# A change to a kernel

A Trainium2 kernel in raw Bass. Each change is traced through the code before it is run; then its result is given, and at the end why.

## The inputs

From the reference program:

~~~python
kernel_name = 'mk_vit_tower_d1_tok_img512_r4_fbbe28'
~~~

The reference program's inputs, by name, type and shape:

~~~text
x: float32 [8, 1, 128, 128]
L0_tok_W1_w: float32 [128, 256]
L0_tok_W1_b: float32 [128]
L0_tok_W1_sw: float32 [128, 256]
L0_tok_W1_sb: float32 [128]
L0_tok_W2_w: float32 [128, 256]
L0_tok_W2_b: float32 [128]
L0_tok_W2_sw: float32 [128, 256]
L0_tok_W2_sb: float32 [128]
L0_tok_W3_w: float32 [128, 128]
L0_tok_W3_b: float32 [128]
L0_tok_eps_in1: float32 [256]
L0_tok_eps_out1: float32 [128]
L0_tok_eps_in2: float32 [256]
L0_tok_eps_out2: float32 [128]
L0_attn_Wqkv: float32 [384, 128]
L0_attn_bqkv: float32 [384]
L0_attn_Wproj: float32 [128, 128]
L0_attn_bproj: float32 [128]
L0_ffn_ln_g: float32 [128]
L0_ffn_ln_b: float32 [128]
L0_ffn_wg_group: float32 [128, 4]
L0_ffn_wg_inner: float32 [4, 128, 8]
L0_ffn_W1: float32 [4, 8, 128, 512]
L0_ffn_b1: float32 [4, 8, 512]
L0_ffn_W2: float32 [4, 8, 512, 128]
L0_ffn_b2: float32 [4, 8, 128]
L0_ffn_gln_g: float32 [4, 128]
L0_ffn_gln_b: float32 [4, 128]
~~~

## The kernel

This version passes the check below. Parts that the changes do not touch are left out, as marked.

~~~python
from contextlib import ExitStack
import numpy as np
import concourse.bass as bass
from concourse import mybir
F32 = mybir.dt.float32
F16 = mybir.dt.float16
ALU = mybir.AluOpType
ACT = mybir.ActivationFunctionType
AX = mybir.AxisListType
P = 128
IMG, PIX, PATCH = 8, 128, 16
SIDE = PIX // PATCH
L = SIDE * SIDE
N = IMG * L
NC = N // P
FEAT = PATCH * PATCH
KF = FEAT // P
D = 128
HEADS = 8
HD = D // HEADS
G, E, H = 4, 8, 512
HC = H // P
SETS = G + 1
EPS = 1e-5
TINY = 2.0 ** -60
B2_AT, W_AT = HC, 8
WCOLS = W_AT + 2 * H
WSPLIT = 4
AHEAD = 2
STEPS = E * HC
LAG = 6
OUT_LAG = 2
RING = 8
ACT_HIGH = (0, 2)
BACK_STEP = 11
Y_ROOT_STEP = 18
MASKS, DVE_MASKS = HEADS // 2, 3
UNITS = 2 * HEADS // MASKS
EARLY = 5
GATES_STEP = 8
SEED_STEP = 12
LOGITS_STEP = 1
GAP_STEP = 4
WARM = (11, 15, 17, 3, 15, 6)
PT_BANK = [6, 7, 0, 1]
ATTN_BANK, SUM_BANK = [2, 4], [3, 5]
PROJ_BANK = [6, 0, 7, 1]
H0_BANK = [4, 5, 0, 1]
def columns(parts):
    at, where = 0, {}
    for name, width in parts:
        where[name] = slice(at, at + width)
        at += width
    return where, at
TOK_PARTS = [("noise_in", KF * 2), ("noise_out", 2), ("noise_row", 2 * D), ("b", 2), ("sb", 2), ("w", KF * 2 * D),
             ("sw", KF * 2 * D)]
MID_PARTS = [("w3T", D), ("b3", D), ("pe", D), ("ident", D), ("wqkvT", 6 * D), ("bqkv", 4), ("bv_cols", P),
             ("cos", L), ("sin", L), ("headmask", HEADS // 2), ("parmask", D), ("wprojT", D), ("bproj", D)]
FFN_PARTS = [("wg", G), ("wgi", G * E), ("ln_g", 1), ("ln_b", 1), ("order", E), ("gln_g", G * D), ("gln_b", D)]
TOK_AT, TOK_W = columns(TOK_PARTS)
MID_AT, MID_W = columns(MID_PARTS)
FFN_AT, FFN_W = columns(FFN_PARTS)
def vit_tower(nc, tok_in, x_in, mid_in, ffn_in, experts, out):
    ctx = ExitStack()
    with ctx:
        def sb(name, shape, dt=F32):
            return ctx.enter_context(nc.sbuf_tensor(name, shape, dt))
        def sem(name):
            return ctx.enter_context(nc.semaphore(name))
        bank = [ctx.enter_context(nc.psum_tensor(f"bank{i}", [P, 512], F32)) for i in range(8)]
        gates_dram = nc.dram_tensor("gates_t", [G * E, N], F32)
        tok = sb("tok", [P, TOK_W])
        patches = sb("patches", [P, KF, N])
        mid = sb("mid", [P, MID_W])
        ffn = sb("ffn", [P, FFN_W])
        def tk(name):
            return tok[:, TOK_AT[name]]
        def md(name):
            return mid[:, MID_AT[name]]
        def ff(name):
            return ffn[:, FFN_AT[name]]
        NOISE = KF * 2 + 2 + 2 * D
        noise_abs = sb("noise_abs", [P, NOISE])
        noise_log = sb("noise_log", [P, NOISE])
        noise_f = sb("noise_f", [P, NOISE])
        w_noise = sb("w_noise", [P, KF * 2 * D])
        w_noisy = sb("w_noisy", [P, KF * 2 * D])
        b_noisy = sb("b_noisy", [P, 2])
        gate_in = sb("gate_in", [P, N])
        gate_cap = sb("gate_cap", [P, N])
        gate_u = sb("gate_u", [P, N])
        gate_n = sb("gate_n", [P, N])
        gate_in_inner = sb("gate_in_inner", [P, N])
        ln_bias = sb("ln_bias", [P, 2])
        warm = sb("warm", [P, N], F16)
        gate_r = sb("gate_r", [P, N])
        gated = sb("gated", [P, N])
        pe_b3 = sb("pe_b3", [P, D])
        h0 = sb("h0", [P, NC, D])
        h0_bproj = sb("h0_bproj", [P, NC, D])
        stats = sb("stats", [P, NC, 6])
        mv = sb("mv", [P, NC, 2])
        small = sb("small", [P, 8, NC])
        xhat = sb("xhat", [P, NC, D])
        xhatT = sb("xhatT", [P, N])
        rot_a = sb("rot_a", [P, 2, N])
        rot_b = sb("rot_b", [P, 2, N])
        qkT = sb("qkT", [P, 2, N])
        iw_rows = sb("iw_rows", [P, E, N])
        k_heads = iw_rows[:].rearrange("p e n -> p (e n)")[:, 0:IMG * MASKS * L].rearrange("p (b h k) -> p b h k", b=IMG, h=MASKS)
        v_heads = sb("v_heads", [P, IMG, D])
        row_max = sb("row_max", [P, NC, HEADS])
        shifted = sb("shifted", [P, NC, HEADS * L])
        probs_both = sb("probs_both", [P, 2, NC, HEADS * L])
        probs, probsT = probs_both[:, 0], probs_both[:, 1]
        h_lo_store = sb("h_lo_store", [P, NC, N])
        sum_log, sum_inv = gate_u, gate_r
        attnT = sb("attnT", [P, N])
        h1 = sb("h1", [P, NC, D])
        zhat = sb("zhat", [P, NC, D])
        zhatT = sb("zhatT", [P, N])
        zT = sb("zT", [P, N])
        wgi_hi = sb("wgi_hi", [P, G * E], F16)
        wgi_lo = sb("wgi_lo", [P, G * E], F16)
        z_hi = sb("z_hi", [P, N], F16)
        z_lo = sb("z_lo", [P, N], F16)
        logits = sb("logits", [P, NC, SETS, E])
        rest = sb("rest", [P, NC, SETS, E])
        equal = sb("equal", [P, NC, SETS, E])
        key = sb("key", [P, NC, SETS, E])
        first = sb("first", [P, NC, SETS, E])
        second = sb("second", [P, NC, SETS, E])
        gates = sb("gates", [P, NC, SETS, E])
        top = sb("top", [P, 8, NC * SETS])
        gatesT = sb("gatesT", [SETS * E, N])
        out_acc = sb("out_acc", [P, NC, D])
        w_stage = sb("w_stage", [P, E, WCOLS])
        minus_b1 = sb("minus_b1", [P, E, HC])
        w_hi = sb("w_hi", [P, WSPLIT, 2 * H], F16)
        w_lo = sb("w_lo", [P, WSPLIT, 2 * H], F16)
        relu = probs_both[:].rearrange("p t c n -> p (t c) n")
        h_hi = shifted[:].rearrange("p c n -> p (c n)").bitcast(F16).rearrange("p (t c n) -> p t c n", t=2, c=HC)
        h_lo = h_lo_store[:].rearrange("p c n -> p (c n)").bitcast(F16).rearrange("p (t c n) -> p t c n", t=2, c=HC)
        o_gated = sb("o_gated", [P, 2, N])
        moe_accT = sb("moe_accT", [P, N])
        moe_sumT = sb("moe_sumT", [P, N])
        y_stats = sb("y_stats", [P, NC, 6])
        y_mv = sb("y_mv", [P, NC, 2])
        y_small = sb("y_small", [P, 6, NC])
        y_gain = sb("y_gain", [P, NC, D])
        x_landed, noise_landed = [sem("x_landed0"), sem("x_landed1")], sem("noise_landed")
        pe_b3_ready = sem("pe_b3_ready")
        tok_landed, mid_landed, ffn_landed = sem("tok_landed"), sem("mid_landed"), sem("ffn_landed")
        w_landed = [sem(f"w_landed{i}") for i in range(E)]
        iw_landed = [sem(f"iw_landed{i}") for i in range(E)]
        gates_stored, out_stored = sem("gates_stored"), sem("out_stored")
        dve_chain, act_chain, pool_chain = sem("dve_chain"), sem("act_chain"), sem("pool_chain")
        noise_ready, noise_root = sem("noise_ready"), sem("noise_root")
        weights_noisy = sem("weights_noisy")
        gate_mm, inner_mm = sem("gate_mm"), sem("inner_mm")
        cap_ready, u_ready = sem("cap_ready"), sem("u_ready")
        gate_copied, n_ready, m_ready = sem("gate_copied"), sem("n_ready"), sem("m_ready")
        denom_inverse, mn_ready = sem("denom_inverse"), sem("mn_ready")
        constants_set = sem("constants_set")
        gated_ready, h0_mm, h0_ready = sem("gated_ready"), sem("h0_mm"), sem("h0_ready")
        h0b_ready, h1_ready = sem("h0b_ready"), sem("h1_ready")
        var_ready, root_ready = sem("var_ready"), sem("root_ready")
        xhat_ready, xhatT_mm, xhatT_ready = sem("xhat_ready"), sem("xhatT_mm"), sem("xhatT_ready")
        qk_mm, v_mm = sem("qk_mm"), sem("v_mm")
        rot_ready, q_ready, k_ready = sem("rot_ready"), sem("q_ready"), sem("k_ready")
        k_heads_dve, k_heads_act, v_ready = sem("k_heads_dve"), sem("k_heads_act"), sem("v_ready")
        scores_mm, shifted_ready, probs_ready = sem("scores_mm"), sem("shifted_ready"), sem("probs_ready")
        sums_mm, sums_inverse = sem("sums_mm"), sem("sums_inverse")
        probsT_mm, probsT_ready = sem("probsT_mm"), sem("probsT_ready")
        attn_mm, attn_ready, proj_mm = sem("attn_mm"), sem("attn_ready"), sem("proj_mm")
        out_seeded = sem("out_seeded")
        zhatT_ready = sem("zhatT_ready")
        wgi_hi_ready, wgi_lo_ready = sem("wgi_hi_ready"), sem("wgi_lo_ready")
        zhat_ready, zT_mm, zT_ready = sem("zhat_ready"), sem("zT_mm"), sem("zT_ready")
        z_hi_ready, z_lo_ready = sem("z_hi_ready"), sem("z_lo_ready")
        logits_mm, gap_ready, gap_exp = sem("logits_mm"), sem("gap_ready"), sem("gap_exp")
        gates_ready, gatesT_mm, gatesT_ready = sem("gates_ready"), sem("gatesT_mm"), sem("gatesT_ready")
        seed_out_mm = sem("seed_out_mm")
        w_hi_ready, w_lo_ready, minus_b1_ready = sem("w_hi_ready"), sem("w_lo_ready"), sem("minus_b1_ready")
        up_done, relu_done = sem("up_done"), sem("relu_done")
        act_hi_done = sem("act_hi_done")
        hi_done, split_done, down_done = sem("hi_done"), sem("split_done"), sem("down_done")
        o_gated_ready, o_summed = sem("o_gated_ready"), sem("o_summed")
        yT_mm, y_var_ready, y_root_ready, yT_read = sem("yT_mm"), sem("y_var_ready"), sem("y_root_ready"), sem("yT_read")
        out_ready, last_gated = sem("out_ready"), sem("last_gated")
        held = sem("held")
        ident = md("ident")
        def half_cols(half):
            return slice(half * N // 2, (half + 1) * N // 2)
        block = ctx.enter_context(nc.Block())
        def wide(ap, shape):
            return ap.to_broadcast(shape)
        def reuse(eng, signal, count):
            if not isinstance(count, int) or count > 0:
                eng.wait_ge(signal, count)
        def from_psum(g, s):
            return s % HC in ACT_HIGH and not (isinstance(g, int) and s < EARLY)
        def high_made(eng, g, s):
            e, c = divmod(s, HC)
            others = [x for x in range(HC) if x not in ACT_HIGH]
            if c in ACT_HIGH:
                eng.wait_ge(act_hi_done, g * (E * len(ACT_HIGH)) + (e * len(ACT_HIGH) + ACT_HIGH.index(c) + 1))
            else:
                eng.wait_ge(hi_done, g * (E * len(others)) + (e * len(others) + others.index(c) + 1))
        @block.sync
        def _(sync):
            first = TOK_AT["w"].start
            sync.dma_start(tok[:, 0:first], tok_in[:, 0:first]).then_inc(noise_landed, 16)
# ... lines 214 to 216 left out
            sync.dma_start(mid[:], mid_in).then_inc(mid_landed, 16)
            sync.dma_start(w_stage[:, 0, :], experts[0]).then_inc(w_landed[0], 16)
            sync.dma_start(ffn[:], ffn_in).then_inc(ffn_landed, 16)
            for e in range(1, E):
                sync.dma_start(w_stage[:, e, :], experts[e]).then_inc(w_landed[e], 16)
            sync.wait_ge(gatesT_ready, 1)
            sync.dma_start(gates_dram[:, :], gatesT[0:G * E, :]).then_inc(gates_stored, 16)
# ... lines 224 to 226 left out
            with sync.Fori(1, G) as g:
                for e in range(E):
# ... lines 229 to 231 left out
                    sync.sem_inc(held, 1)
                    sync.dma_start(w_stage[:, e, :], experts[bass.ds(expert, 1), :, :].squeeze(0)).then_inc(w_landed[e], 16)
                    sync.dma_start(iw_rows[:, e, :], gates_dram[bass.ds(expert, 1), :].to_broadcast([P, N])).then_inc(iw_landed[e], 16)
            for e in range(AHEAD):
                sync.wait_ge(w_lo_ready, (G - 1) * E + e + 1)
                sync.wait_ge(relu_done, (G - 1) * STEPS + HC * (e + 1))
                sync.dma_start(w_stage[:, e, 0:HC], experts[e, :, 0:HC]).then_inc(w_landed[e], 16)
            for half in range(2):
                sync.wait_ge(out_ready, 2 * half + 2)
# ... lines 241 to 243 left out
        def _(pe):
            def keep_warm(n, spare):
                for _ in range(n):
                    nc.tensor.matmul(bank[spare][:], warm[:, 0:P], warm[:], start=True, stop=True)
# ... lines 248 to 328 left out
            def gate_logits():
                pe.wait_ge(wgi_lo_ready, 1)
                for c in range(NC):
                    cols = slice(c * P, (c + 1) * P)
                    dst = bank[6][:, 128 + c * G * E:128 + (c + 1) * G * E]
                    nc.tensor.matmul(dst, z_hi[:, cols], wgi_hi[:], start=True, stop=False)
                    nc.tensor.matmul(dst, z_lo[:, cols], wgi_hi[:], start=False, stop=False)
                    nc.tensor.matmul(dst, z_hi[:, cols], wgi_lo[:], start=False, stop=True)
                pe.wait_ge(zhatT_ready, 2)
                for c in range(NC):
                    mm = nc.tensor.matmul(bank[6][:, c * G:(c + 1) * G], zhatT[:, c * P:(c + 1) * P], ff("wg"), start=True, stop=True)
                mm.then_inc(logits_mm, 1)
            def up(g, s):
                e, c = divmod(s, HC)
                if c == 0:
                    pe.wait_ge(w_hi_ready, g * E + (e + 1))
                    pe.wait_ge(w_lo_ready, g * E + (e + 1))
                reuse(pe, split_done if from_psum(g, s - HC) else relu_done, g * STEPS + (s + 1 - HC))
                cols = slice(c * P, (c + 1) * P)
                nc.tensor.matmul(bank[c][:], w_hi[:, e % WSPLIT, cols], z_hi[:], start=True, stop=False)
                nc.tensor.matmul(bank[c][:], w_hi[:, e % WSPLIT, cols], z_lo[:], start=False, stop=False)
                nc.tensor.matmul(bank[c][:], w_lo[:, e % WSPLIT, cols], z_hi[:], start=False, stop=True).then_inc(up_done, 1)
            def down(g, s):
                e, c = divmod(s, HC)
                pe.wait_ge(split_done, g * STEPS + (s + 1))
                if c == 0:
                    reuse(pe, o_gated_ready, g * E + (e - 1))
                cols = slice(H + c * D, H + (c + 1) * D)
                o = bank[4 + e % 2]
                nc.tensor.matmul(o[:], w_hi[:, e % WSPLIT, cols], h_hi[:, e % 2, c, :], start=(c == 0), stop=False)
                nc.tensor.matmul(o[:], w_hi[:, e % WSPLIT, cols], h_lo[:, e % 2, c, :], start=False, stop=False)
                nc.tensor.matmul(o[:], w_lo[:, e % WSPLIT, cols], h_hi[:, e % 2, c, :], start=False, stop=(c == HC - 1)).then_inc(down_done, 1)
            def back(g):
                pe.wait_ge(o_summed, g * E)
                for c in range(NC):
                    nc.tensor.transpose(bank[6][:, c * P:(c + 1) * P], moe_sumT[:, c * P:(c + 1) * P], ident).then_inc(yT_mm, 1)
            def back_last(part):
                for c in range(NC):
                    cols = slice(c * P, (c + 1) * P)
                    if part == 0:
                        if c == 0:
                            pe.wait_ge(o_summed, G * E - 2)
                            pe.wait_ge(relu_done, G * STEPS)
                        nc.tensor.matmul(bank[c][:, 0:P], moe_accT[:, cols], ident, start=True, stop=False)
                    if part == 1:
                        if c == 0:
                            pe.wait_ge(o_gated_ready, G * E - 1)
                        nc.tensor.matmul(bank[c][:, 0:P], o_gated[:, (E - 2) % 2, cols], ident, start=False, stop=False)
                    if part == 2:
                        pe.wait_ge(last_gated, c + 1)
                        nc.tensor.matmul(bank[c][:, 0:P], o_gated[:, (E - 1) % 2, cols], ident, start=False, stop=True).then_inc(yT_mm, 1)
            def gates_turn():
                pe.wait_ge(gates_ready, 1)
                for c in range(NC):
                    mm = nc.tensor.transpose(bank[7][0:SETS * E, c * P:(c + 1) * P], gates[:, c].rearrange("p s e -> p (s e)"), ident)
                mm.then_inc(gatesT_mm, 1)
            def out_bias():
                pe.wait_ge(gatesT_ready, 1)
                for c in range(NC):
                    mm = nc.tensor.matmul(bank[7][:, c * P:(c + 1) * P], gatesT[:, c * P:(c + 1) * P],
                                          ffn[0:SETS * E, FFN_AT["gln_b"]], start=True, stop=True)
                mm.then_inc(seed_out_mm, 1)
            def group(g):
                for s in range(STEPS):
                    if isinstance(g, int):
                        if s == 0:
                            pe.wait_ge(z_hi_ready, 2)
                            pe.wait_ge(z_lo_ready, 2)
                        up(g, s)
                        if s == LOGITS_STEP:
                            gate_logits()
                        if s >= LAG:
                            down(g, s - LAG)
                        if s == GATES_STEP:
                            gates_turn()
                        if s == SEED_STEP:
                            out_bias()
                    else:
                        up(g, s)
                        down(g, s - LAG)
                        if s == BACK_STEP:
                            back(g)
            group(0)
            with pe.Fori(1, G) as g:
                group(g)
            for s in range(-LAG, 0):
                down(G, s)
                if s == -2:
                    back_last(0)
            back_last(1)
            back_last(2)
        @block.scalar
        def _(act):
            chain = [0]
            def link(ins):
                chain[0] += 1
                ins.then_inc(act_chain, 1)
                act.wait_ge(act_chain, chain[0])
            def root(src, tmp, dst, ready):
                link(nc.scalar.activation(tmp, src, ACT.Ln))
                nc.scalar.activation(dst, tmp, ACT.Exp, scale=-0.5).then_inc(ready, 1)
            def split_hi(e):
                nc.scalar.activation(minus_b1[:, e, :], w_stage[:, e, 0:HC], ACT.Copy, scale=-1.0).then_inc(minus_b1_ready, 1)
                nc.scalar.activation(w_hi[:, e % WSPLIT, :], w_stage[:, e, W_AT:], ACT.Copy).then_inc(w_hi_ready, 1)
            act.preload_act_table_set("natural_log_exp_and_others")
            act.wait_ge(constants_set, 1)
            act.wait_ge(noise_ready, 1)
            link(nc.scalar.activation(noise_log[:], noise_abs[:], ACT.Ln, bias=ln_bias[:, 0:1]))
            nc.scalar.activation(noise_abs[:], noise_log[:], ACT.Exp, scale=-0.5).then_inc(noise_root, 1)
            def gate_exp(half):
                act.wait_ge(cap_ready, half + 1)
                nc.scalar.activation(gate_u[:, half_cols(half)], gate_cap[:, half_cols(half)], ACT.Exp).then_inc(u_ready, 1)
            def gate_copy(half):
                nc.scalar.activation(gate_in[:, half_cols(half)], bank[half][:, 0:N // 2], ACT.Identity, bias=b_noisy[:, 0:1]).then_inc(gate_copied, 1)
            def denominator(half):
                act.wait_ge(n_ready, half + 1)
                link(nc.scalar.activation(gate_cap[:, half_cols(half)], gate_n[:, half_cols(half)], ACT.Ln, bias=ln_bias[:, 1:2]))
                nc.scalar.activation(gate_r[:, half_cols(half)], gate_cap[:, half_cols(half)], ACT.Exp, scale=-1.0).then_inc(denom_inverse, 1)
            gate_exp(0)
            gate_copy(0)
            gate_exp(1)
            gate_copy(1)
            denominator(0)
            denominator(1)
            for e in range(2):
                act.wait_ge(w_landed[e], 16)
                split_hi(e)
            act.wait_ge(ffn_landed, 16)
            nc.scalar.activation(wgi_hi[:], ff("wgi"), ACT.Copy).then_inc(wgi_hi_ready, 1)
            act.wait_ge(var_ready, 1)
            root(small[:, 0, :], small[:, 1, :], small[:, 2, :], root_ready)
            for half in range(2):
                act.wait_ge(xhatT_mm, 2 * half + 2)
                nc.scalar.activation(xhatT[:, half_cols(half)], bank[6 + half][:, half_cols(half)], ACT.Copy).then_inc(xhatT_ready, 1)
            for e in range(2, WSPLIT):
                act.wait_ge(w_landed[e], 16)
                split_hi(e)
            act.wait_ge(k_ready, 1)
            for h in range(DVE_MASKS, MASKS):
                nc.scalar.activation(k_heads[:, :, h, :], qkT[:, 1, :].rearrange("p (b l) -> p b l", b=IMG), ACT.Copy,
                                     scale=mid[:, MID_AT["headmask"].start + h:MID_AT["headmask"].start + h + 1]).then_inc(k_heads_act, 1)
            for i in range(2):
                act.wait_ge(v_mm, i + 1)
                nc.scalar.activation(v_heads[:, 4 * i:4 * i + 4, :], bank[i][:].rearrange("p (b d) -> p b d", b=4), ACT.Copy).then_inc(v_ready, 1)
            def turned_out(c):
                act.wait_ge(probsT_mm, c + 1)
                nc.scalar.activation(probsT[:, c, :], bank[PT_BANK[c]][:], ACT.Copy).then_inc(probsT_ready, 1)
            def inverse_sums(half):
                cols = slice(half * N // 2, (half + 1) * N // 2)
                act.wait_ge(sums_mm, 2 * half + 2)
                link(nc.scalar.activation(sum_log[:, cols], bank[SUM_BANK[half]][:, cols], ACT.Ln))
                nc.scalar.activation(sum_inv[:, cols], sum_log[:, cols], ACT.Exp, scale=-1.0).then_inc(sums_inverse, 1)
            for c in range(NC):
                act.wait_ge(shifted_ready, c + 1)
                nc.scalar.activation(probs[:, c, :], shifted[:, c, :], ACT.Exp, scale=float(HD) ** -0.5).then_inc(probs_ready, 1)
                if c >= 1:
                    turned_out(c - 1)
            turned_out(NC - 1)
            inverse_sums(0)
            inverse_sums(1)
            act.wait_ge(var_ready, 3)
            root(small[:, 0:2, :], small[:, 2:4, :], small[:, 4:6, :], root_ready)
            for half in range(2):
                act.wait_ge(zT_ready, half + 1)
                nc.scalar.activation(z_hi[:, half_cols(half)], zT[:, half_cols(half)], ACT.Copy).then_inc(z_hi_ready, 1)
            for half in range(2):
                nc.scalar.activation(zhatT[:, half_cols(half)], bank[4 + half][:, half_cols(half)], ACT.Copy).then_inc(zhatT_ready, 1)
            def y_root(g):
                act.wait_ge(y_var_ready, g)
                if isinstance(g, int):
                    act.wait_ge(y_var_ready, g)
                nc.scalar.activation(y_small[:, 1, :], y_small[:, 0, :], ACT.Ln).then_inc(y_root_ready, 1)
                act.wait_ge(y_root_ready, 2 * g - 1)
                nc.scalar.activation(y_small[:, 2, :], y_small[:, 1, :], ACT.Exp, scale=-0.5).then_inc(y_root_ready, 1)
            def group(g):
                for s in range(STEPS):
                    e, c = divmod(s, HC)
                    if isinstance(g, int) and s == GATES_STEP + 1:
                        act.wait_ge(gatesT_mm, 1)
                        nc.scalar.activation(gatesT[:], bank[7][0:SETS * E, :], ACT.Copy).then_inc(gatesT_ready, 1)
                    if c == HC - 1 and (not isinstance(g, int) or e + AHEAD >= WSPLIT):
                        n = e + AHEAD
                        act.wait_ge(w_landed[n % E], g * 16 + 16 * (1 + n // E))
                        reuse(act, down_done, g * STEPS + HC * (n - WSPLIT + 1))
                        split_hi(n % E)
                    act.wait_ge(up_done, g * STEPS + (s + 1))
                    reuse(act, split_done, g * STEPS + (s + 1 - RING))
                    high_done = act_hi_done if c in ACT_HIGH else hi_done
                    b1 = w_stage[:, e, c:c + 1]
                    if from_psum(g, s):
                        reuse(act, down_done, g * STEPS + (s + 1 - 2 * HC))
                        nc.scalar.activation(h_hi[:, e % 2, c, :], bank[c][:], ACT.Relu, bias=b1).then_inc(high_done, 1)
                        high_made(act, g, s)
                        act.wait_ge(minus_b1_ready, g * E + (e + 1))
                        nc.scalar.activation(relu[:, s % RING, :], h_hi[:, e % 2, c, :], ACT.Identity, bias=minus_b1[:, e, c:c + 1]).then_inc(relu_done, 1)
                    else:
                        nc.scalar.activation(relu[:, s % RING, :], bank[c][:], ACT.Relu, bias=b1).then_inc(relu_done, 1)
                        if isinstance(g, int) and s < EARLY:
                            act.wait_ge(relu_done, g * STEPS + (s + 1))
                            nc.scalar.activation(h_hi[:, e % 2, c, :], relu[:, s % RING, :], ACT.Copy).then_inc(high_done, 1)
                    if isinstance(g, int) and s == GAP_STEP:
                        act.wait_ge(gap_ready, 1)
                        nc.scalar.activation(top[:, 5, :], top[:, 4, :], ACT.Exp).then_inc(gap_exp, 1)
                    if s == Y_ROOT_STEP and not isinstance(g, int):
                        y_root(g)
            group(0)
            with act.Fori(1, G) as g:
                group(g)
            y_root(G)
        @block.gpsimd
        def _(pool):
            def split_lo(e):
                nc.gpsimd.tensor_tensor(w_lo[:, e % WSPLIT, :], w_stage[:, e, W_AT:], w_hi[:, e % WSPLIT, :], ALU.subtract).then_inc(w_lo_ready, 1)
            nc.gpsimd.memset(warm[:], 1.0).then_inc(pool_chain, 1)
            nc.gpsimd.memset(ln_bias[:, 0:1], TINY).then_inc(pool_chain, 1)
            nc.gpsimd.memset(ln_bias[:, 1:2], 2.0).then_inc(pool_chain, 1)
            pool.wait_ge(pool_chain, 3)
            pool.sem_inc(constants_set, 1)
            for half in range(2):
                cols = half_cols(half)
                pool.wait_ge(m_ready, half + 1)
                nc.gpsimd.tensor_tensor(gate_in_inner[:, cols], gate_in_inner[:, cols], gate_n[:, cols], ALU.mult).then_inc(mn_ready, 1)
            for e in range(2):
                pool.wait_ge(w_hi_ready, e + 1)
                split_lo(e)
            pool.wait_ge(wgi_hi_ready, 1)
            nc.gpsimd.tensor_tensor(wgi_lo[:], ff("wgi"), wgi_hi[:], ALU.subtract).then_inc(wgi_lo_ready, 1)
            pool.wait_ge(mid_landed, 16)
            pool.wait_ge(h0_ready, NC)
            nc.gpsimd.tensor_tensor(h0_bproj[:], h0[:], md("bproj").unsqueeze(1).to_broadcast([P, NC, D]), ALU.add).then_inc(h0b_ready, 1)
            pool.wait_ge(rot_ready, 2)
            nc.gpsimd.tensor_tensor(qkT[:, 0, :], rot_a[:, 0, :], rot_b[:, 0, :], ALU.add).then_inc(q_ready, 1)
            for e in range(2, WSPLIT):
                pool.wait_ge(w_hi_ready, e + 1)
                split_lo(e)
            for s in range(EARLY):
                high_made(pool, 0, s)
                nc.gpsimd.tensor_tensor(h_lo[:, s // HC % 2, s % HC, :], relu[:, s % RING, :], h_hi[:, s // HC % 2, s % HC, :], ALU.subtract).then_inc(split_done, 1)
            def sum_output(g, e):
                if isinstance(g, int):
                    g, e = g + e // E, e % E
                pool.wait_ge(o_gated_ready, g * E + (e + 1))
                if not (isinstance(g, int) and g == 0 and e == 0):
                    pool.wait_ge(o_summed, g * E + e)
                pool.sem_inc(held, 1)
                nc.gpsimd.tensor_tensor(moe_sumT[:] if e % E == E - 1 else moe_accT[:], zT[:] if e % E == 0 else moe_accT[:], o_gated[:, e % 2, :], ALU.add).then_inc(o_summed, 1)
            def group(g):
                for e in range(E):
                    if not isinstance(g, int) or e + AHEAD >= WSPLIT:
                        pool.wait_ge(w_hi_ready, g * E + (e + AHEAD + 1))
                        split_lo((e + AHEAD) % E)
                    if not isinstance(g, int) or e >= OUT_LAG:
                        sum_output(g, e - OUT_LAG)
            group(0)
            with pool.Fori(1, G) as g:
                group(g)
        @block.vector
        def _(dve):
            chain = [0]
            def link(ins):
                chain[0] += 1
                ins.then_inc(dve_chain, 1)
                dve.wait_ge(dve_chain, chain[0])
            def newton(ve, y, t, out_):
                link(nc.vector.scalar_tensor_tensor(t, y, -0.5, y, ALU.mult, ALU.mult))
                link(nc.vector.tensor_tensor(t, t, ve, ALU.mult))
                link(nc.vector.scalar_tensor_tensor(out_, t, 1.5, y, ALU.add, ALU.mult))
            def variance():
                for c in range(NC):
                    ins = nc.vector.bn_aggr(mv[:, c, :], stats[:, c, :])
                link(ins)
                nc.vector.tensor_scalar(small[:, 0, :], mv[:, :, 1], EPS, None, ALU.add).then_inc(var_ready, 1)
            dve.wait_ge(noise_landed, 16)
            nc.vector.scalar_tensor_tensor(noise_abs[:], tok[:, 0:NOISE], -1.0, tok[:, 0:NOISE], ALU.mult, ALU.max).then_inc(noise_ready, 1)
            dve.wait_ge(noise_root, 1)
            link(nc.vector.tensor_tensor(noise_f[:], tok[:, 0:NOISE], noise_abs[:], ALU.mult))
            f_in = noise_f[:, 0:KF * 2]
            f_out = noise_f[:, KF * 2:KF * 2 + 2]
            f_row = noise_f[:, KF * 2 + 2:NOISE].rearrange("p (w n) -> p w n", w=2)
            w_noise4 = w_noise[:].rearrange("p (k w n) -> p k w n", k=KF, w=2)
            sw4 = tk("sw").rearrange("p (k w n) -> p k w n", k=KF, w=2)
            dve.wait_ge(tok_landed, 16)
            for w in range(2):
                link(nc.vector.tensor_tensor(w_noise4[:, :, w, :], sw4[:, :, w, :], f_row[:, w, :].unsqueeze(1).to_broadcast([P, KF, D]), ALU.mult))
                for k in range(KF):
                    i = 2 * k + w
                    cols = slice(i * D, (i + 1) * D)
                    ins = nc.vector.scalar_tensor_tensor(w_noisy[:, cols], w_noise[:, cols], f_in[:, i:i + 1], tk("w")[:, cols], ALU.mult, ALU.add)
                ins.then_inc(weights_noisy, 1)
            link(nc.vector.tensor_tensor(b_noisy[:], tk("sb"), f_out, ALU.mult))
            link(nc.vector.tensor_tensor(b_noisy[:], b_noisy[:], tk("b"), ALU.add))
            for half in range(2):
                cols = half_cols(half)
                dve.wait_ge(gate_mm, half + 1)
                nc.vector.tensor_scalar(gate_cap[:, cols], bank[half][:, 0:N // 2], b_noisy[:, 0:1], 20.0, ALU.add, ALU.min).then_inc(cap_ready, 1)
            for half in range(2):
                cols = half_cols(half)
                dve.wait_ge(u_ready, half + 1)
                nc.vector.scalar_tensor_tensor(gate_n[:, cols], gate_u[:, cols], 2.0, gate_u[:, cols], ALU.add, ALU.mult).then_inc(n_ready, 1)
            dve.wait_ge(mid_landed, 16)
            nc.vector.tensor_tensor(pe_b3[:], md("pe"), md("b3"), ALU.add).then_inc(pe_b3_ready, 1)
            def gate_inner(half):
                cols = half_cols(half)
                dve.wait_ge(inner_mm, half + 1)
                dve.wait_ge(gate_copied, half + 1)
                dve.wait_ge(n_ready, half + 1)
                nc.vector.scalar_tensor_tensor(gate_in_inner[:, cols], bank[2 + half][:, 0:N // 2], b_noisy[:, 1:2], gate_in[:, cols], ALU.add, ALU.mult).then_inc(m_ready, 1)
            gate_inner(0)
            refine = {}
            for step in range(4):
                for half in range(2):
                    cols = half_cols(half)
                    if (step, half) == (0, 1):
                        gate_inner(1)
                    if step == 0:
                        dve.wait_ge(denom_inverse, half + 1)
                        ins = nc.vector.scalar_tensor_tensor(gate_u[:, cols], gate_n[:, cols], 2.0, gate_r[:, cols], ALU.add, ALU.mult)
                    if step == 1:
                        ins = nc.vector.scalar_tensor_tensor(gate_u[:, cols], gate_u[:, cols], 2.0, gate_r[:, cols], ALU.subtract, ALU.mult)
                    if step == 2:
                        dve.wait_ge(mn_ready, half + 1)
                        nc.vector.scalar_tensor_tensor(gated[:, cols], gate_in_inner[:, cols], -1.0, gate_u[:, cols], ALU.mult, ALU.mult).then_inc(gated_ready, 1)
                    if step < 2:
                        chain[0] += 1
                        ins.then_inc(dve_chain, 1)
                        refine[step, half] = chain[0]
                    nxt = (step, 1) if half == 0 else (step + 1, 0)
                    if nxt[0] in (1, 2):
                        dve.wait_ge(dve_chain, refine[nxt[0] - 1, nxt[1]])
            dve.wait_ge(pe_b3_ready, 1)
            for c in range(NC + 1):
                if c < NC:
                    dve.wait_ge(h0_mm, c + 1)
                    nc.vector.tensor_tensor(h0[:, c], bank[H0_BANK[c]][:, c * P:(c + 1) * P], pe_b3[:], ALU.add).then_inc(h0_ready, 1)
                if c >= 1:
                    dve.wait_ge(h0_ready, c)
                    ins = nc.vector.bn_stats(stats[:, c - 1, :], h0[:, c - 1, :])
            link(ins)
            variance()
            dve.wait_ge(root_ready, 1)
            newton(small[:, 0, :], small[:, 2, :], small[:, 3, :], small[:, 6, :])
            for c in range(NC):
                nc.vector.tensor_scalar(xhat[:, c, :], h0[:, c, :], mv[:, c, 0:1], small[:, 6, c:c + 1], ALU.subtract, ALU.mult).then_inc(xhat_ready, 1)
            for n, (i, name, table) in enumerate([(0, "q", "cos"), (0, "qs", "sin"), (1, "k", "cos"), (1, "ks", "sin")]):
                src = {"q": 0, "qs": 1, "k": 2, "ks": 3}[name]
                dst = rot_a if table == "cos" else rot_b
                dve.wait_ge(qk_mm, src + 1)
                turned = (nc.vector.scalar_tensor_tensor(dst[:, i, :].rearrange("p (b l) -> p b l", b=IMG), bank[4 + src][:].rearrange("p (b l) -> p b l", b=IMG),
                                                    mid[:, MID_AT["bqkv"].start + src:MID_AT["bqkv"].start + src + 1],
                                                    md(table).unsqueeze(1).to_broadcast([P, IMG, L]), ALU.add, ALU.mult))
                if i == 0:
                    turned.then_inc(rot_ready, 1)
                elif table == "cos":
                    turned.then_inc(dve_chain, 1)
                    chain[0] += 1
                else:
                    link(turned)
                    nc.vector.tensor_tensor(qkT[:, i, :], rot_a[:, i, :], rot_b[:, i, :], ALU.add).then_inc(k_ready, 1)
                    dve.wait_ge(k_ready, 1)
                    for h in range(DVE_MASKS):
                        nc.vector.tensor_scalar(k_heads[:, :, h, :], qkT[:, 1, :].rearrange("p (b l) -> p b l", b=IMG),
                                                mid[:, MID_AT["headmask"].start + h:MID_AT["headmask"].start + h + 1], None, ALU.mult).then_inc(k_heads_dve, 1)
            for c in range(NC):
                dve.wait_ge(scores_mm, c + 1)
                s3 = bank[2 + c][:].rearrange("p (h k) -> p h k", h=HEADS)
                link(nc.vector.tensor_reduce(row_max[:, c, :], s3, AX.X, ALU.max))
                nc.vector.tensor_tensor(shifted[:, c, :].rearrange("p (h k) -> p h k", h=HEADS), s3,
                                        wide(row_max[:, c, :].unsqueeze(2), [P, HEADS, L]), ALU.subtract).then_inc(shifted_ready, 1)
            for half in range(2):
                cols = slice(half * N // 2, (half + 1) * N // 2)
                dve.wait_ge(attn_mm, 2 * half + 2)
# ... lines 700 to 761 left out
            def seed_out():
                dve.wait_ge(out_seeded, NC)
                dve.wait_ge(seed_out_mm, 1)
                link(nc.vector.tensor_tensor(out_acc[:], bank[7][:].rearrange("p (c d) -> p c d", c=NC), out_acc[:], ALU.add))
            def high(g, s):
                e, c = divmod(s, HC)
                dve.wait_ge(relu_done, g * STEPS + (s + 1))
                reuse(dve, down_done, g * STEPS + (s + 1 - 2 * HC))
                nc.vector.tensor_copy(h_hi[:, e % 2, c, :], relu[:, s % RING, :]).then_inc(hi_done, 1)
            def low(g, s):
                e, c = divmod(s, HC)
                high_made(dve, g, s)
                if from_psum(g, s):
                    dve.wait_ge(relu_done, g * STEPS + (s + 1))
                    dve.wait_ge(minus_b1_ready, g * E + (e + 1))
                    nc.vector.scalar_tensor_tensor(h_lo[:, e % 2, c, :], bank[c][:], minus_b1[:, e, c:c + 1], relu[:, s % RING, :],
                                                   ALU.max, ALU.subtract).then_inc(split_done, 1)
                else:
                    nc.vector.tensor_tensor(h_lo[:, e % 2, c, :], relu[:, s % RING, :], h_hi[:, e % 2, c, :], ALU.subtract).then_inc(split_done, 1)
            def gate_last():
                dve.wait_ge(down_done, G * STEPS)
                dve.wait_ge(iw_landed[E - 1], G * 16)
                dve.wait_ge(o_summed, G * E - 2)
                for c in range(NC):
                    cols = slice(c * P, (c + 1) * P)
                    nc.vector.scalar_tensor_tensor(o_gated[:, (E - 1) % 2, cols], bank[4 + (E - 1) % 2][:, cols], w_stage[:, E - 1, B2_AT:B2_AT + 1],
                                                   iw_rows[:, E - 1, cols], ALU.add, ALU.mult).then_inc(last_gated, 1)
            def gate_output(g, e):
                dve.wait_ge(down_done, g * STEPS + HC * (e + 1))
                dve.wait_ge(iw_landed[e % E], g * 16 + (16 if e >= 0 else 0))
                reuse(dve, o_summed, g * E + (e - 1))
                nc.vector.scalar_tensor_tensor(o_gated[:, e % 2, :], bank[4 + e % 2][:], w_stage[:, e % E, B2_AT:B2_AT + 1], iw_rows[:, e % E, :], ALU.add, ALU.mult).then_inc(o_gated_ready, 1)
            def y_chunk(g, c):
                return bank[c][:, 0:P] if isinstance(g, int) else bank[6][:, c * P:(c + 1) * P]
            YLINKS = 8
            Y_PARTS = 5
            Y_AT = {13: 0, 16: 1, 18: 2, 21: 3, 24: 4}
            def y_link(ins, g, n):
                ins.then_inc(yT_read, 1)
                dve.wait_ge(yT_read, g * YLINKS + (n + 1 - YLINKS))
            def y_out(g, part):
                if part == 0:
                    for c in range(NC):
                        dve.wait_ge(yT_mm, (g - 1) * NC + (c + 1) if isinstance(g, int) else g * NC)
                        ins = nc.vector.bn_stats(y_stats[:, c, :], y_chunk(g, c))
                    y_link(ins, g, 0)
# ... lines 808 to 813 left out
                if part == 2:
                    for c in range(NC):
                        if isinstance(g, int):
                            gain = ffn[:, FFN_AT["gln_g"].start + (g - 1) * D:FFN_AT["gln_g"].start + g * D]
                        else:
# ... lines 819 to 821 left out
                if part == 3:
# ... lines 823 to 826 left out
                    y_link(nc.vector.scalar_tensor_tensor(y_small[:, 4, :], y_small[:, 3, :], 1.5, y, ALU.add, ALU.mult), g, 5)
                    if isinstance(g, int):
                        gw = gates[:, :, G, g - 1]
                    else:
                        gw = gates[:, :, G, bass.ds(g - 1, 1)].rearrange("p c a -> p (c a)")
                    y_link(nc.vector.tensor_tensor(y_small[:, 5, :], y_small[:, 4, :], gw, ALU.mult), g, 6)
                if part == 4:
                    for c in range(NC):
                        ins = nc.vector.scalar_tensor_tensor(out_acc[:, c, :], y_gain[:, c, :], y_small[:, 5, c:c + 1], out_acc[:, c, :], ALU.mult, ALU.add)
                        if isinstance(g, int) and c < NC - 1:
                            ins.then_inc(out_ready, 1)
                    y_link(ins, g, 7)
            def group(g):
                for s in range(STEPS):
                    if isinstance(g, int) and s < EARLY:
                        continue
                    if isinstance(g, int) and s == EARLY:
                        dve.wait_ge(split_done, EARLY)
                    if s % HC not in ACT_HIGH:
                        high(g, s)
                    low(g, s)
                    if isinstance(g, int):
                        if s == SEED_STEP + 2:
                            seed_out()
                    if s % HC == 2 and (s >= 2 * HC or not isinstance(g, int)):
                        gate_output(g, s // HC - 2)
                    if not isinstance(g, int) and s in Y_AT:
                        y_out(g, Y_AT[s])
            group(0)
# ... lines 856 to 862 left out
def shape_tables():
# ... lines 864 to 875 left out
    order = np.tile(np.arange(E, 0, -1, dtype=np.float32), (P, 1))
    return {"pe": np.concatenate([pe] * (P // L)), "cos": cos, "sin": sin, "headmask": headmask,
            "parmask": parmask, "order": order, "ident": np.eye(P, dtype=np.float32)}
def kernel(**inputs):
# ... lines 880 to 883 left out
    def rows(v):
        return np.broadcast_to(v.reshape(1, -1), (P, v.size))
    def pack(parts, values):
        return np.ascontiguousarray(np.concatenate([values[n].reshape(P, w) for n, w in parts], axis=1))
    def feat(wa, wb):
        return np.stack([wa, wb]).reshape(2, D, KF, P).transpose(3, 2, 0, 1)
# ... lines 890 to 924 left out
    args = [nc.dram_tensor(n, v.shape, F32, kind="ExternalInput").ap() for n, v in arrays.items()]
    out = nc.dram_tensor("out", (N, D), F32, kind="ExternalOutput").ap()
# ... lines 927 to 930 left out
~~~

## The check

Each version is built for the chip and then run in the instruction-level simulator with its race detector on. The run must end, and the outputs must be finite and agree with the reference within bounds. A version can fail by a data race, a semaphore race, a deadlock, NaN or inf, wrong values, a read of memory that it has not written, or a refusal by the build. The simulator fills memory that was never written with NaN and refuses most reads of bytes that still belong to an earlier tile.

## Change 1, to the kernel above

~~~diff
--- before.py
+++ after.py
@@ -31,7 +31,7 @@
 LAG = 6
 OUT_LAG = 2
 RING = 8
-ACT_HIGH = (0, 2)
+ACT_HIGH = (1, 3)
 BACK_STEP = 11
 Y_ROOT_STEP = 18
 MASKS, DVE_MASKS = HEADS // 2, 3
~~~

### Trace

1. The diff has one hunk: `ACT_HIGH = (0, 2)` becomes `(1, 3)`. Through `from_psum`, `high_made`, `high_done` and `if s % HC not in ACT_HIGH`, it decides which chunks c have their high half made by ScalarE from `bank[c]`, with VectorE reading `bank[c]` again in `low`. It touches PSUM banks 0 to 3, `h_hi`, `h_lo`, `relu`, `hi_done`, `act_hi_done`, `relu_done` and `split_done`. No size or address changes.

2. Early steps, g=0, s=0..4. `from_psum` is False for `s < EARLY`, so ScalarE writes `relu` and then copies to `h_hi`. `high_done` is now `hi_done` for s=0,2,4 (counts 1,2,3) and `act_hi_done` for s=1,3 (1,2). Pool's `high_made(pool, 0, s)` has others=[0,2]: s=0 waits hi 1, s=1 act 1, s=2 hi 2, s=3 act 2, s=4 (e=1) hi 3. The counts match.

3. Could `hi_done`, raised by ScalarE and later by VectorE, be met by the wrong increment? VectorE first runs `dve.wait_ge(split_done, EARLY)`. Pool's fifth split comes only after hi 3, which is ScalarE's last increment there. VectorE's first `high` is now s=6, giving 4, and `high_made` for s=6 (e=1, c=2) asks 1*2+1+1=4. No semaphore race.

4. First PSUM steps. At s=5 ScalarE writes `h_hi` from `bank[1]`, act count 3; `high_made` asks 1*2+0+1=3. VectorE `low(0,5)` waits act 3, `relu_done` 6 and `minus_b1_ready` 2, so its read of `bank[1]` follows ScalarE's read. PE's `up(0,9)` takes `from_psum(0,5)`=True and waits `split_done` 6, the count of `low(0,5)`. The bank is protected.

5. Loop boundary, g=1. `up(1,0)` uses -4%4=0, not in (1,3): `relu_done` 29, the count of the old s=28, now a relu chunk. `up(1,1)` uses -3%4=1: `split_done` 30, the count of s=29. `up(1,3)` waits `split_done` 32, the count of s=31. These are right.

6. Deadlock? A middle trip: `up(g,17)` waits for the split of s=13. That needs ScalarE's high of 13, which waits `down_done` for s=5, issued by PE at s=11. VectorE's y part at s=13 comes after `low(13)`, and `back` is issued at s=11. Nothing waits on a later item.

7. The tail. Who else writes banks 0 to 3 after the last `up`? `back_last(0)` runs after `down(G,-2)` and writes `bank[c][:, 0:P]` for c=0..3. Its explicit waits are `pe.wait_ge(o_summed, G * E - 2)` and `pe.wait_ge(relu_done, G * STEPS)`. The prior `down(G,-2)` waited `split_done` G*STEPS-1 = 127.
With G=4 the last group's steps 28..31 have split counts 125..128. The earlier tuple had VectorE reading banks 0 and 2 at steps 28 and 30, counts 125 and 127, both covered. Now the readers are steps 29 and 31: bank 1, count 126, is covered; bank 3, count 128, is not.

8. Does another wait cover count 128? `relu_done` 128 comes from ScalarE's `activation(relu..., ACT.Identity...)` at s=31. VectorE's `low` itself waits for that value before reading `bank[3]`, so it precedes the read rather than following it.
`o_summed` 30 needs `o_gated_ready` 30, from `gate_output(3, 5)`, issued by VectorE at s=30, before `low(3,31)`. Pool's sum says nothing about step 31. `down(G,-1)`, which waits 128, is issued after `back_last(0)`.

9. The two accesses are therefore PE's `nc.tensor.matmul(bank[c][:, 0:P], moe_accT[:, cols], ident, start=True, stop=False)` at c=3 and VectorE's `scalar_tensor_tensor(h_lo..., bank[c][:], ...)` at s=31. They share columns 0..127 of bank 3 on all partitions. The Trainium skill's PSUM page says a TensorE write and a VectorE read of one bank and quadrant at once is a collision that the hardware does not arbitrate. PE could also overwrite the value before VectorE reads it, spoiling `h_lo`.

10. Remaining consumers: `gate_last` uses bank 5 and waits all downs. `gate_output` and `Y_AT` do not depend on the tuple. Lines of `y_out` and the vector tail are left out, but no VectorE wait there can make PE wait before `back_last(0)`.

11. Ranking: the early counts, reuse waits and liveness close. The bank 3 write against the last VectorE read has no ordering on any schedule, so the race detector should report it; wrong values are only a possible consequence. A data race is forecast.

Verdict before the run: it fails with a data race (chance of passing: 4 in 100).

### Result

The version failed with a data race.

~~~text
PsumBankConflict: PSUM bank conflict (core 0): PE WRITE(bank3) and the earlier DVE READ(bank3) both use PSUM bank 3, partitions 0-31, and nothing orders them: the earlier instruction is DVE instruction #393 and engine PE is only synchronized with DVE instructions through #392.
Prior Instruction I-2667 : DVE TensorScalarPtr wait:S[minus_b1_ready]>=R[DVE_tmp_2647] out=[dt.float16@h_lo_store_set+3584:[[4096, 128], [1, 512]]] in=[dt.float32@bank3_set:[[512, 128], [1, 512]], dt.float32@minus_b1_set+31:[[32, 128], [1, 1]], dt.float32@probs_both_set+3584:[[4096, 128], [1, 512]]] op0=AluOpType.max reverse0=False op1=AluOpType.subtract reverse1=False apply_transpose=False is_tensor_scalar_addr=False is_scalar_tensor_tensor=True is_tensor_tensor_scan=False negate_second_output=False  update:S[split_done]++1
Current Instruction I-1143 :  PE Matmult out=[dt.float32@bank3_set:[[512, 128], [1, 128]]] in=[dt.float32@mid_set+384:[[1928, 128], [1, 128]], dt.float32@moe_accT_set+384:[[512, 128], [1, 128]]] start_tensor_calc=True stop_tensor_calc=False tile_size=(128, 128) tile_position=(0, 0) 
~~~

## Trying a fix

Steps 7 to 9 found this fault. `h_lo_store_set+3584` and `minus_b1_set+31` identify DVE #393 as step 31's `low`; `moe_accT_set+384` identifies `back_last(0)` at c=3. PE knows DVE only through #392, so the repair here supplies `split_done` 128 before that write.

~~~diff
--- before.py
+++ after.py
@@ -370,4 +370,5 @@
                             pe.wait_ge(o_summed, G * E - 2)
                             pe.wait_ge(relu_done, G * STEPS)
+                            pe.wait_ge(split_done, G * STEPS)
                         nc.tensor.matmul(bank[c][:, 0:P], moe_accT[:, cols], ident, start=True, stop=False)
                     if part == 1:
~~~

The new wait puts the bank 3 write after the last VectorE read, while `relu_done` still covers ScalarE's reads. It cannot close a cycle: step 31 on VectorE needs downs only through step 23, already issued, and `down(G, -1)` waits for the same 128 anyway. The loop's reuse counts follow `from_psum`. The remaining risk is a second fault in the left-out tail, which seems small. Chance of passing: 94 in 100.

The patched version passed the check.

The run confirms that waiting for `split_done` at `G * STEPS` orders the bank 3 write and exposes no second fault; the patched version was not run on a chip. The patch cures the fault and keeps `ACT_HIGH = (1, 3)`. Placed at c=0, the wait also holds back the writes to banks 0 to 2, which did not need it, so their possible overlap with the last split is given up. A wait before c=3 alone would keep it (not run).

## Why change 1 failed

The deciding rule is that two engines' uses of one PSUM bank and quadrant need an order; it stands in the message and in the Trainium skill's PSUM page. Before the change, bank 3's last reader was ScalarE, covered by `relu_done` 128, and VectorE's late reads of banks 0 and 2 were covered by `split_done` 127. That page says hardware does not arbitrate and colliding reads mostly get wrong data, so a chip is exposed too (not run).

The trace in hindsight. The forecast was right. Steps 7 and 8 decided it, and they hold: the count that PE had waited for was one short, and the two other waits were ruled out. The left-out vector tail that step 10 mentions does not carry the verdict, since the PE waits from `group(0)` to `back_last(0)` are printed. The failing run stopped at this pair; the patched version's pass then bears out the counts of steps 2 to 6 in the simulator, not on a chip. Neither run shows whether `h_lo` would have been spoiled.

To carry over. When a constant changes which engine reads a PSUM bank last, recount the waits before the next use of each bank by another engine, in the loop and at the tail. A count one short of the new last reader, or a semaphore raised before that read, does not by itself protect the bank.
